# A change to a kernel

A Trainium2 kernel in raw Bass. Each change is traced through the code before it is run; then its result is given, and at the end why.

## The inputs

From the reference program:

~~~python
kernel_name = 'mk_gnn_resnorm_d1_gnn_r32_854637'
_drawn_inputs = setup_inputs
def setup_inputs(seed: int=0):
    np.random.seed(seed)
    _w = jnp.asarray
    def _rec_inputs():
        import jax
        import jax.numpy as jnp
        _gk = jax.random.key(seed)
        x = -0.000202 + 1 * jax.random.normal(jax.random.fold_in(_gk, 1), (50000, 128), jnp.float32)
        src = jax.random.randint(jax.random.fold_in(_gk, 2), (25000,), 0, 50000, jnp.int32)
        dst = jax.random.randint(jax.random.fold_in(_gk, 3), (25000,), 0, 50000, jnp.int32)
        _o = jnp.argsort(dst, stable=True)
        src = src[_o]
        dst = dst[_o]
        edge_attr_128 = -5.16925e-05 + 1.00005 * jax.random.normal(jax.random.fold_in(_gk, 11), (25000, 128), jnp.float32)
        return (x, src, dst, edge_attr_128)
    x, src, dst, edge_attr_128 = _rec_inputs()
    def _L0_gnn_setup():
        import jax, jax.numpy as jnp
        import numpy as np
        N_NODES = 50000
        N_EDGES = 25000
        D = 128
        key = jax.random.key(seed)
        ks = jax.random.split(key, 6)
        node_feat = jax.random.normal(ks[0], (N_NODES, D), dtype=jnp.float32)
        edge_index = jax.random.randint(ks[1], (2, N_EDGES), 0, N_NODES, dtype=jnp.int64)
        edge_attr = jax.random.normal(ks[2], (N_EDGES, D), dtype=jnp.float32)
        W1 = jax.random.normal(ks[3], (D, 2 * D), dtype=jnp.float32) * (1.0 / np.sqrt(D))
        b1 = jnp.zeros((2 * D,), dtype=jnp.float32)
        W2 = jax.random.normal(ks[4], (2 * D, D), dtype=jnp.float32) * (1.0 / np.sqrt(2 * D))
        b2 = jnp.zeros((D,), dtype=jnp.float32)
        return {'node_feat': node_feat, 'edge_index': edge_index, 'edge_attr': edge_attr, 'W1': W1, 'b1': b1, 'W2': W2, 'b2': b2}
    _L0_gnn_all = _L0_gnn_setup()
    _L0_gnn_in = {k: v for k, v in _L0_gnn_all.items() if k in ('W1', 'b1', 'W2', 'b2')}
    del _L0_gnn_all
    return {'x': x, 'src': src, 'dst': dst, 'edge_attr_128': edge_attr_128, 'L0_gnn_W1': _L0_gnn_in['W1'], 'L0_gnn_b1': _L0_gnn_in['b1'], 'L0_gnn_W2': _L0_gnn_in['W2'], 'L0_gnn_b2': _L0_gnn_in['b2']}
def setup_inputs(seed=0):
    import zlib
    import numpy as np
    out = dict(_drawn_inputs(seed))
    spreads = {'L0_gnn_b1': (0.0, 0.1), 'L0_gnn_b2': (0.0, 0.1)}
    factors = {}
    for name, (base, spread) in spreads.items():
        noise = np.random.default_rng([zlib.crc32(name.encode()), seed]).standard_normal(out[name].shape)
        drawn = base * np.exp(spread * noise) if base else spread * noise
        out[name] = jnp.asarray(drawn.astype(out[name].dtype))
    for name, factor in factors.items():
        out[name] = (out[name] * factor).astype(out[name].dtype)
    return out
~~~

## The kernel

This version passes the check below. Parts that the changes do not touch are left out, as marked.

~~~python
import concourse.bass as bass
from concourse import mybir
from contextlib import ExitStack
FP32 = mybir.dt.float32
FP32R = mybir.dt.float32r
INT32 = mybir.dt.int32
ALU = mybir.AluOpType
ACT = mybir.ActivationFunctionType
AX_X = mybir.AxisListType.X
LN_EPS = 1e-5
T = 3
G = 128 * T
BANK_TILES = 4
K = 2
EW = 128
SPLIT = 72
LO = [0, 56]
WP = 72
END_LO, END_WP = 32, 96
BOUNDS = [0, T * SPLIT, G]
FIRST_ROW = 2
LP, LT = 80, 1
ROWS = 125
ENDS_MARKED, ENDS_FOUND, ENDS_CHECKED = 8, 10, 12
ORDER_FOUND, ORDER_CHECKED, LIMITS_CHECKED = 14, 16, 18
TARGETS_FOUND, TARGETS_CHECKED, CHECKED = (20, 22), 26, 30
LAST_DST_AT = 24
POOL_FROM, POOL_BACK = 4, 8
FAR = float(1 << 20)
EB, XB, ZB, YB, SB = 6, 6, 8, 6, 8
X_FIRST, X_AHEAD = 2, 5
GATHER_AHEAD = 4
EA_FIRST, EA_AHEAD = 2, 5
FIRST_GROUPS, FIRST_CHUNKS = 3, 6
FIRST_SELS = [(0, 0, 0, 128), (0, 1, 56, 128),
              (1, 1, 0, 92), (1, 2, 0, 128), (1, 3, 72, 128),
              (2, 2, 0, 56), (2, 3, 0, 128), (2, 4, 16, 128), (2, 5, 88, 128)]
LOWER, LOWER_STEP = T * (56 - 72), T * 72
UPPER, UPPER_STEP, UPPER_CHUNKS = G, T * 92, 3
PARTS = {g: [slice(0, 1), slice(1, 2)] for g in range(FIRST_GROUPS)}
FLAGS = 7 + FIRST_CHUNKS + UPPER_CHUNKS
def partitions(g, c):
    return LP if g == c["LAST"] else 128
def tiles(g, c):
    return LT if g == c["LAST"] else T
def windows(g, c):
    return 1 if g == c["LAST"] else K
def parts(g, c):
    return PARTS.get(g, [slice(0, windows(g, c))])
def parts_to(g, c):
    return sum(len(parts(i, c)) for i in range(g))
def loads_to(slot, g):
    return 16 * len(range(slot, g + 1, EB))
def gathers_to(slot, g, c):
    return 16 * sum(windows(i, c) for i in range(slot, g + 1, EB) if i >= FIRST_GROUPS)
def rows(dram, g, c):
    t = tiles(g, c)
    return dram[g * G:g * G + partitions(g, c) * t, :].rearrange("(p t) d -> p t d", t=t)
def window_start_of(nc, g, c):
    _, starts = nc.values_load_multi_w_load_instructions(
        c["starts_row"][0:1, bass.ds(g - FIRST_ROW, 1), 0:1].rearrange("a g k -> a (g k)"), engines=(mybir.EngineType.SP,),
        min_val=0, max_val=c["LAST_WINDOW"],
        skip_runtime_bounds_check_because="prepare clamps every start to the last window, and sums of row and count are not negative")
    return starts[0]
def start_x(sp, x, g, slot, c):
    sp.dma_start(c["x_sb"][0:partitions(g, c), slot, 0:tiles(g, c), :], rows(x, g, c)).then_inc(c["x_loaded"][slot], 16)
def start_edge_attr(sp, edge_attr, g, first, c):
    n = windows(g, c)
    sp.dma_start(c["pre_msg"][:, g % EB, 0:n, :],
                 edge_attr[bass.ds(first, n * EW), :].rearrange("(k p) d -> p k d", p=EW)).then_inc(c["ea_loaded"][g % EB], 16)
def start_gather(nc, x, g, k, loaded, c):
    index = c["last_pairs"][:, 0:1] if g == c["LAST"] else c["src_of"][:, g - FIRST_ROW, k:k + 1]
    nc.gpsimd.indirect_dma_start(
        out=c["x_src"][:, g % EB, k, :], out_offset=None, in_=x,
        in_offset=bass.IndirectOffsetOnAxis(ap=index, axis=0)).then_inc(loaded, 16)
def start_windows(nc, pairs, c):
    nc.gpsimd.indirect_dma_start(
        out=c["window"][:, :, :].rearrange("g e a -> g (e a)"), out_offset=None, in_=pairs,
        in_offset=bass.IndirectOffsetOnAxis(ap=c["window_start_i"][:, 0:1], axis=0)).then_inc(c["window_loaded"], 16)
def start_first_gather(nc, x, k, c):
    g, place = divmod(k, K)
    nc.gpsimd.indirect_dma_start(
        out=c["x_src"][:, g, place, :], out_offset=None, in_=x,
        in_offset=bass.IndirectOffsetOnAxis(ap=c["first_pairs"][:, k, 0:1], axis=0)).then_inc(c["first_loaded"][2 * g + place], 16)
def select_first(nc, i, c):
    g, k, p0, p1 = FIRST_SELS[i]
    return nc.vector.tensor_scalar(
        c["first_sel"][:, i, :].rearrange("p (t q) -> p t q", t=T)[:, :, p0:p1],
        c["node_in_group"][:, :].rearrange("p (t q) -> p t q", t=T)[:, :, p0:p1],
        c["first_dst"][:, k:k + 1], float(0 - g * G), ALU.subtract, ALU.is_equal).then_inc(c["first_sel_ready"], 1)
def target_nodes(nc, dve, dst_ps, c):
    R = c["R"]
    base = c["node_row"][:, 0, :]
    dve.wait_ge(c["dst_T_ready"], 1)
    nc.vector.tensor_tensor(c["dst_of"][:, :, 0], dst_ps[:, 0, :], base, ALU.subtract)
    nc.vector.scalar_tensor_tensor(c["dst_of"][:, 0:R - 1, 1], dst_ps[:, 1, 0:R - 1], -float(T * LO[1]), base[:, 0:R - 1],
                                   ALU.add, ALU.subtract)
    return nc.vector.scalar_tensor_tensor(c["dst_of"][:, R - 1:R, 1], dst_ps[:, 1, R - 1:R], -float(T * END_LO), base[:, R - 1:R],
                                          ALU.add, ALU.subtract)
def turn_windows(nc, pe, src_ps, dst_ps, c):
    R = c["R"]
    pe.wait_ge(c["window_loaded"], 16)
    for a, ps, ready in ((0, src_ps, c["src_T_ready"]), (1, dst_ps, c["dst_T_ready"])):
        for k in range(K):
            last = nc.tensor.transpose(ps[:, k, :], c["window"][:, k * EW:(k + 1) * EW, a], c["ident"][0:R, 0:R])
        last.then_inc(ready, 1)
def prepare(nc, x, edge_attr, dst, pairs, w1, b1, w2, b2, c, sb, sem):
    edges, = dst.shape
    ROW = edges // ROWS
    R, LAST_WINDOW, HC = c["R"], c["LAST_WINDOW"], c["HC"]
# ... lines 111 to 114 left out
    found_ps = [ps[0:R, 0:ROW + 1] for ps in (prep_ps[0], prep_ps[1], prep_ps[1])]
    starts_ps = prep_ps[0][0:1, 0:R]
    sums_ps = prep_ps[0][0:1, R:R + FLAGS]
    ones_col = sb("ones_col", [128, 1])
    row_of = sb("row_of", [ROWS, 1])
    lowest = sb("lowest", [ROWS, 1])
    first_of = sb("first_of", [ROWS, 1])
    dst_rows = sb("dst_rows", [ROWS, ROW], INT32)
    dst_first = sb("dst_first", [ROWS, 1], INT32)
    dst_prev = sb("dst_prev", [ROWS, ROW], INT32)
    first_pairs, first_dst = c["first_pairs"], c["first_dst"]
    row_steps = sb("row_steps", [ROWS, ROW + 1])
    unsorted = sb("unsorted", [ROWS, ROW - 1])
    node_row = c["node_row"]
    row_before = sb("row_before", [ROWS, K + 1, R])
    before_in_row = sb("before_in_row", [R, K + 1, ROW])
    in_row = sb("in_row", [R, K + 1])
    edge_start = sb("edge_start", [R, K + 1])
    split = sb("split", [R, 1])
    window_start = sb("window_start", [R, 1])
    window_start_i = c["window_start_i"]
    violations = sb("violations", [128, FLAGS])
# ... lines 137 to 139 left out
    dst_least = sb("dst_least", [128, 1])
    table_mark = sb("table_mark", [128, 1])
    dst_loaded = sem("dst_loaded")
    prev_cleared = sem("prev_cleared")
    prev_loaded = sem("prev_loaded")
    first_loaded = sem("first_loaded")
    pairs_loaded = [sem(f"pairs_loaded{i}") for i in range(2)]
    more_pairs_loaded = sem("more_pairs_loaded")
    first_dst_ready = c["first_dst_ready"]
    w1_loaded, w2_loaded = c["w1_loaded"], c["w2_loaded"]
    pool_consts = c["pool_consts"]
    ident_ready = sem("ident_ready")
    vec = sem("vec")
    eps_ready = sem("eps_ready")
    row_steps_ready = sem("row_steps_ready")
    row_before_ready = sem("row_before_ready")
    row_found = sem("row_found")
    start_ready = c["start_ready"]
    starts_ready = sem("starts_ready")
# ... lines 159 to 161 left out
    def prepare_sync(sp):
        sp.dma_start(dst_first[:, :], bass.AP(dst.tensor, 0, [[ROW, ROWS], [1, 1]]),
                     allow_slow_non_contiguous=True).then_inc(first_loaded, 16)
        sp.dma_start(dst_rows[:, :], dst.rearrange("(r e) -> r e", e=ROW)).then_inc(dst_loaded, 16)
        sp.dma_start(dst_prev[1:ROWS, :], dst[0:edges - ROW].rearrange("(r e) -> r e", e=ROW)).then_inc(prev_loaded, 16)
        start_x(sp, x, 0, 0, c)
        start_edge_attr(sp, edge_attr, 0, 0, c)
        sp.dma_start(c["w1_sb"][:, :], w1).then_inc(w1_loaded, 16)
        for h in range(HC):
            sp.dma_start(c["b1_sb"][:, h:h + 1], b1[h * 128:(h + 1) * 128].rearrange("(p a) -> p a", a=1)).then_inc(w1_loaded, 16)
        sp.wait_ge(c["first_loaded"][0], 16)
        start_edge_attr(sp, edge_attr, 1, K * EW, c)
        start_x(sp, x, 1, 1, c)
        sp.dma_start(c["w2_sb"][:, :, :], w2.rearrange("(c p) n -> p c n", p=128)).then_inc(w2_loaded, 16)
        start_edge_attr(sp, edge_attr, 2, 2 * K * EW, c)
        sp.wait_ge(c["window_loaded"], 16)
        start_x(sp, x, 2, 2, c)
        sp.dma_start(b2_sb[:, 0, :], b2.rearrange("(a n) -> a n", a=1).to_broadcast([128, b2.shape[0]])).then_inc(c["b2_loaded"], 16)
    def prepare_gpsimd(pool):
# ... lines 181 to 186 left out
        nc.gpsimd.memset(ident[:, :], 0.0).then_inc(pool_consts, 1)
        pool.wait_ge(pool_consts, 4)
        nc.gpsimd.affine_select(out=ident[:, :], in_=ident[:, :], compare_op=ALU.not_equal, fill=1.0,
                                base=0, pattern=[[-1, 128]], channel_multiplier=1).then_inc(ident_ready, 1)
# ... lines 191 to 193 left out
                       allow_small_or_imprecise_dtypes=True).then_inc(pool_consts, 1)
        nc.gpsimd.iota(c["upper"][:, :], pattern=[[UPPER_STEP, UPPER_CHUNKS]], base=UPPER, channel_multiplier=0,
                       allow_small_or_imprecise_dtypes=True).then_inc(pool_consts, 1)
        for k in range(2):
            pool.wait_ge(pairs_loaded[k], 16)
            start_first_gather(nc, x, k, c)
        pool.wait_ge(more_pairs_loaded, 16)
        start_first_gather(nc, x, 2, c)
        start_first_gather(nc, x, 3, c)
        pool.wait_ge(start_ready, 1)
        start_windows(nc, pairs, c)
        start_first_gather(nc, x, 4, c)
# ... lines 206 to 211 left out
    def done(ins):
        chain[0] += 1
        ins.then_inc(vec, 1)
        return chain[0]
    def link(dve, ins):
        dve.wait_ge(vec, done(ins))
    def count_before(dve, k, i):
        dve.wait_ge(row_found, i + 1)
        return done(nc.vector.tensor_scalar(before_in_row[:, k, :], found_ps[k][:, 1:ROW + 1], range_node[:, k:k + 1], None,
                                            ALU.is_lt, ALU.add, accum_out=in_row[:, k:k + 1]))
    counted = [0, 0, 0, 0]
    def count_starts(dve):
        counted[0] = count_before(dve, 0, 0)
        counted[1] = count_before(dve, 1, 1)
    def first_edges(dve):
        dve.wait_ge(vec, counted[0])
        counted[2] = done(nc.vector.tensor_scalar(edge_start[:, 0:1], found_ps[0][:, 0:1], in_row[:, 0:1], float(EW), ALU.add, ALU.add))
    def split_edges(dve):
        dve.wait_ge(vec, counted[1])
        dve.wait_ge(vec, counted[2])
        counted[3] = done(nc.vector.scalar_tensor_tensor(split[:, :], found_ps[1][:, 0:1], in_row[:, 1:2], edge_start[:, 0:1], ALU.add, ALU.min))
    def start_edges(dve):
        dve.wait_ge(vec, counted[3])
        nc.vector.tensor_scalar(window_start_i[:, :], split[:, :], float(LAST_WINDOW), 0.0, ALU.min, ALU.max).then_inc(start_ready, 1)
        nc.vector.tensor_scalar(window_start[:, :], split[:, :], float(LAST_WINDOW), 0.0, ALU.min, ALU.max).then_inc(starts_ready, 1)
    def mark_ends(dve):
        nc.vector.tensor_scalar(row_before[:, K, :], node_row[0:ROWS, K, :], first_of[:, 0:1], None,
                                ALU.is_gt).then_inc(row_before_ready, 1)
    def check_ends(dve):
        dve.wait_ge(vec, count_before(dve, K, K))
        link(dve, nc.vector.tensor_tensor(edge_start[:, K:K + 1], found_ps[K][:, 0:1], in_row[:, K:K + 1], ALU.add))
        nc.vector.scalar_tensor_tensor(violations[0:R, 0:1], edge_start[:, K:K + 1], -float((K - 1) * EW), window_start[:, :],
                                       ALU.add, ALU.is_gt)
    def find_order(dve):
        link(dve, nc.vector.tensor_tensor(unsorted[:, :], dst_rows[:, 0:ROW - 1], dst_rows[:, 1:ROW], ALU.is_gt))
    def check_order(dve):
        nc.vector.reduce_max(violations[0:ROWS, 1:2], unsorted[:, :], AX_X)
        nc.vector.tensor_tensor(violations[0:ROWS, 2:3], dst_prev[:, ROW - 1:ROW], dst_rows[:, 0:1], ALU.is_gt)
    def check_limits(dve):
        nc.vector.tensor_tensor(violations[0:R, 3:4], edge_start[:, K:K + 1], most[:, :], ALU.is_gt)
        nc.vector.tensor_tensor(violations[0:R, 4:5], edge_start[:, K:K + 1], least[:, :], ALU.is_lt)
        nc.vector.tensor_tensor(violations[:, 7:7 + FIRST_CHUNKS], first_dst[:, :], c["lower"][:, :], ALU.is_lt)
        nc.vector.tensor_tensor(violations[:, 7 + FIRST_CHUNKS:FLAGS], first_dst[:, 0:UPPER_CHUNKS], c["upper"][:, :],
                                ALU.is_ge).then_inc(flags_ready, 1)
    def find_targets(dve, k):
        if k == 0:
            link(dve, nc.vector.tensor_reduce(dst_most[:, :], c["dst_of"][:, :, 0], AX_X, ALU.max))
        else:
            link(dve, nc.vector.tensor_reduce(dst_least[:, :], c["dst_of"][:, :, 1], AX_X, ALU.min))
    def check_targets(dve):
        nc.vector.tensor_scalar(violations[:, 5:6], dst_most[:, :], float(BOUNDS[1]) - 0.5, None, ALU.is_gt)
        nc.vector.tensor_scalar(violations[:, 6:7], dst_least[:, :], -0.5, None, ALU.is_lt).then_inc(flags_ready, 1)
    def set_general(dve):
        dve.wait_ge(flags_summed, 1)
        nc.vector.reduce_max(c["general"][:, :], sums_ps, AX_X)
    def find_ends(pe):
        pe.wait_ge(row_before_ready, 2)
        nc.tensor.matmul(found_ps[K], row_before[:, K, :], row_steps[:, :], start=True, stop=True).then_inc(row_found, 1)
    def sum_flags(pe):
        pe.wait_ge(flags_ready, 2)
        pe.wait_ge(c["src_of_ready"], 1)
        nc.tensor.matmul(sums_ps, ones_col[:, :], violations[:, :], start=True, stop=True).then_inc(flags_summed, 1)
    def prepare_vector(dve):
        nc.vector.memset(dst_prev[0:1, :], 0).then_inc(prev_cleared, 1)
        nc.vector.memset(eps_col[:, :], LN_EPS).then_inc(eps_ready, 1)
        nc.vector.memset(ones_col[:, :], 1.0)
        nc.vector.memset(violations[:, :], 0.0)
        link(dve, nc.vector.memset(most[:, :], FAR))
        nc.vector.memset(most[0:1, :], float((FIRST_CHUNKS - 1) * EW))
        dve.wait_ge(pool_consts, 1)
        nc.vector.tensor_scalar(lowest[:, :], row_of[:, :], FAR, -1.0, ALU.mult, ALU.add)
        link(dve, nc.vector.memset(row_steps[:, 0:1], float(ROW)))
        nc.vector.memset(row_steps[0:1, 0:1], -float(EW))
        dve.wait_ge(pool_consts, 2)
        for k in range(1, K + 1):
            last = nc.vector.tensor_scalar(node_row[:, k, :], node_row[:, k, :], float(BOUNDS[k]), None, ALU.add)
        link(dve, last)
        dve.wait_ge(pool_consts, 3)
        for k in range(1, K + 1):
            last = nc.vector.tensor_scalar(range_node[:, k:k + 1], range_node[:, k:k + 1], float(BOUNDS[k]), None, ALU.add)
        link(dve, last)
        nc.vector.tensor_scalar(least[:, :], range_node[:, K:K + 1], c["LAST"] * G - 0.5, float(edges - 2 * EW), ALU.is_gt, ALU.mult)
        dve.wait_ge(first_loaded, 16)
        link(dve, nc.vector.tensor_tensor(first_of[:, :], dst_first[:, :], lowest[:, :], ALU.min))
        nc.vector.tensor_scalar(row_before[:, 0:K, :], node_row[0:ROWS, 0:K, :], first_of[:, 0:1], None,
                                ALU.is_gt).then_inc(row_before_ready, 1)
        dve.wait_ge(dst_loaded, 16)
        dve.wait_ge(prev_loaded, 16)
        dve.wait_ge(prev_cleared, 1)
        nc.vector.tensor_tensor(row_steps[:, 1:ROW + 1], dst_rows[:, :], dst_prev[:, :], ALU.subtract).then_inc(row_steps_ready, 1)
        dve.wait_ge(pool_consts, 5)
        dve.wait_ge(first_dst_ready, 1)
        select_first(nc, 0, c)
        select_first(nc, 1, c)
    def prepare_scalar(act):
        for k in range(2):
            act.dma_start(first_pairs[:, k, :], pairs[k * EW:(k + 1) * EW, :]).then_inc(pairs_loaded[k], 16)
        act.dma_start(first_pairs[:, 2:FIRST_CHUNKS, :], pairs[2 * EW:FIRST_CHUNKS * EW, :].rearrange("(k p) a -> p k a", p=EW),
                      allow_slow_non_contiguous=True).then_inc(more_pairs_loaded, 16)
        act.wait_ge(eps_ready, 1)
        nc.scalar.activation(table_mark[:, :], eps_col[:, :], ACT.Sqrt)
        for k in range(2):
            act.wait_ge(pairs_loaded[k], 16)
        nc.scalar.activation(first_dst[:, 0:2], first_pairs[:, 0:2, 1], ACT.Copy).then_inc(first_dst_ready, 1)
        act.wait_ge(more_pairs_loaded, 16)
        nc.scalar.activation(first_dst[:, 2:FIRST_CHUNKS], first_pairs[:, 2:FIRST_CHUNKS, 1], ACT.Copy).then_inc(first_dst_ready, 1)
    def prepare_tensor(pe):
        pe.wait_ge(ident_ready, 1)
        keep_busy(5, 128)
        pe.wait_ge(row_before_ready, 1)
        pe.wait_ge(row_steps_ready, 1)
        for k in range(K):
            nc.tensor.matmul(found_ps[k], row_before[:, k, :], row_steps[:, :], start=True, stop=True).then_inc(row_found, 1)
        pe.wait_ge(c["x_loaded"][0], 16)
        for t in range(T):
            nc.tensor.matmul(c["hT_ps"][:, t, :], c["x_sb"][:, 0, t, :], ident[:, :], is_transpose=True,
                             start=(t == 0), stop=False, skip_group_check=True)
        keep_busy(1, 256)
    def keep_busy(times, columns):
        for _ in range(times):
            nc.tensor.matmul(c["h1T_ps"][0].rearrange("p t n -> p (t n)")[:, 0:columns], ident[:, :],
                             ident[:, :] if columns == 128 else c["x_sb"][:, 0, 0:2, :].rearrange("p t d -> p (t d)"),
                             start=True, stop=True)
    def turn_starts(pe):
        pe.wait_ge(starts_ready, 1)
        nc.tensor.matmul(starts_ps, window_start[:, 0:1], ident[0:R, 0:R], start=True, stop=True).then_inc(starts_summed, 1)
    return dict(sync=prepare_sync, gpsimd=prepare_gpsimd, vector=prepare_vector, scalar=prepare_scalar, tensor=prepare_tensor,
                keep_busy=keep_busy, turn_starts=turn_starts, count_starts=count_starts, first_edges=first_edges,
                split_edges=split_edges, start_edges=start_edges, mark_ends=mark_ends, find_ends=find_ends, check_ends=check_ends,
                find_order=find_order, check_order=check_order, check_limits=check_limits, find_targets=find_targets,
                check_targets=check_targets, set_general=set_general, sum_flags=sum_flags)
def main_path(nc, x, pairs, edge_attr, out, c, sb, sem, checks):
    D = x.shape[1]
    GROUPS, LAST, HC = c["GROUPS"], c["LAST"], c["HC"]
# ... lines 346 to 349 left out
    R, END = c["R"], LAST - 1
# ... lines 351 to 353 left out
    def sum_bank(g):
        return bank_of[g].rearrange("p (t n) -> p t n", t=BANK_TILES) if g in bank_of else hT_ps
# ... lines 356 to 393 left out
    def inside(g):
        return 0 <= g < GROUPS
    def main_sync(sp):
        def load_x(g):
            if g >= XB:
                sp.wait_ge(z_ready, g - XB + 1)
            start_x(sp, x, g, g % XB, c)
        def load_ea(g):
            first = c["EDGES"] - EW if g == LAST else window_start_of(nc, g, c)
            if g >= EB:
                sp.wait_ge(msg_lo_ready, parts_to(g - EB + 1, c))
            start_edge_attr(sp, edge_attr, g, first, c)
        def store(g):
            if g < LAST - 3:
                sp.wait_ge(y_ready, g + 1)
                if g >= POOL_FROM:
                    sp.wait_ge(y_tile_ready, g - POOL_FROM + 1)
            else:
                sp.wait_ge(y_pool_ready, g - (LAST - 3) + 1)
            if g >= LAST - 2:
                sp.wait_ge(y_act_ready, g - (LAST - 2) + 1)
            sp.dma_start(rows(out, g, c), y[:, g % YB, :, :]).then_inc(out_stored[g % YB], 16)
# ... lines 416 to 433 left out
        def third_tile(g):
            pool.wait_ge(shift_ready, g + 1)
            pool.wait_ge(out_stored[g % YB], (g // YB) * 16)
            nc.gpsimd.tensor_scalar(y[:, g % YB, 2, :], z[:, g % ZB, 2, :], rstd[:, g % SB, 2:3], shift[:, g % SB, 2:3],
                                    ALU.mult, ALU.add).then_inc(y_tile_ready, 1)
# ... lines 439 to 458 left out
    def main_vector(dve):
# ... lines 460 to 476 left out
        def edge_attr_there(g):
            dve.wait_ge(ea_loaded[g % EB], loads_to(g % EB, g))
        def add_edge_attr(g, i=0):
            ks = parts(g, c)[i]
            if g <= FIRST_GROUPS:
                edge_attr_there(g)
            if g < FIRST_GROUPS:
                dve.wait_ge(c["first_loaded"][2 * g + i], 16)
            else:
                dve.wait_ge(xsrc_loaded[g % EB], gathers_to(g % EB, g, c))
            nc.vector.tensor_tensor(pre_msg[:, g % EB, ks, :], pre_msg[:, g % EB, ks, :], x_src[:, g % EB, ks, :],
                                    ALU.add).then_inc(sum_ready, 1)
        def low_part(g, i=0):
            ks = parts(g, c)[i]
            dve.wait_ge(msg_hi_ready, parts_to(g, c) + i + 1)
            nc.vector.scalar_tensor_tensor(msg_lo[:, g % EB, ks, :], pre_msg[:, g % EB, ks, :], 0.0,
                                           msg_hi[:, g % EB, ks, :].bitcast(FP32), ALU.max, ALU.subtract).then_inc(msg_lo_ready, 1)
        def add_bias(g):
            p, n = partitions(g, c), tiles(g, c)
            if g == 0:
                dve.wait_ge(c["b2_loaded"], 16)
            dve.wait_ge(h2_summed, g + 1)
            nc.vector.tensor_tensor(h2[0:p, g % 2, 0:n, :], h2_ps[g % 2][0:p, 0:n, :], b2_sb[0:p, :, :].to_broadcast([p, n, D]),
                                    ALU.add).then_inc(h2_ready, 1)
        def z_free(g):
            if g >= ZB:
                dve.wait_ge(y_ready, g - ZB + 1)
                if g - ZB >= POOL_FROM:
                    dve.wait_ge(y_tile_ready, g - ZB - POOL_FROM + 1)
        def add_x(g):
            p, n = partitions(g, c), tiles(g, c)
            dve.wait_ge(h2_ready, g + 1)
            nc.vector.scalar_tensor_tensor(z[0:p, g % ZB, 0:n, :], h2[0:p, g % 2, 0:n, :], 0.0, x_sb[0:p, g % XB, 0:n, :],
                                           ALU.max, ALU.add).then_inc(z_ready, 1)
        def statistics(g):
            p = partitions(g, c)
            dve.wait_ge(z_ready, g + 1)
            for t in range(tiles(g, c)):
                last = nc.vector.bn_stats(stats[0:p, g % SB, t, :], z[0:p, g % ZB, t, :])
            last.then_inc(stats_ready, 1)
        def aggregate(g):
            p = partitions(g, c)
            dve.wait_ge(stats_ready, g + 1)
            for t in range(tiles(g, c)):
                if t == 1 and g >= 1 and inside(g + 3):
                    edge_attr_there(g + 3)
                last = nc.vector.bn_aggr(mean_var[0:p, g % SB, t, :], stats[0:p, g % SB, t, :])
            last.then_inc(var_ready, 1)
        def reciprocal(g):
            p, n = partitions(g, c), tiles(g, c)
            dve.wait_ge(std_ready, g + 1)
            nc.vector.reciprocal(rstd[0:p, g % SB, 0:n], std[0:p, g % SB, 0:n]).then_inc(rstd_ready, 1)
        def shifts(g):
            p, n = partitions(g, c), tiles(g, c)
            dve.wait_ge(rstd_ready, g + 1)
            nc.vector.scalar_tensor_tensor(shift[0:p, g % SB, 0:n], mean_var[0:p, g % SB, 0:n, 0], -1.0, rstd[0:p, g % SB, 0:n],
                                           ALU.mult, ALU.mult).then_inc(shift_ready, 1)
        def normal_tile(g, t):
            p = partitions(g, c)
            dve.wait_ge(shift_ready, g + 1)
            dve.wait_ge(out_stored[g % YB], (g // YB) * 16)
            return nc.vector.tensor_scalar(y[0:p, g % YB, t, :], z[0:p, g % ZB, t, :], rstd[0:p, g % SB, t:t + 1],
                                           shift[0:p, g % SB, t:t + 1], ALU.mult, ALU.add)
        checks["count_starts"](dve)
        checks["first_edges"](dve)
        add_edge_attr(0, 0)
        checks["split_edges"](dve)
        dve.wait_ge(c["first_dst_ready"], 2)
        select_first(nc, 2, c)
        checks["start_edges"](dve)
        low_part(0, 0)
        add_edge_attr(0, 1)
        select_first(nc, 3, c)
        low_part(0, 1)
# ... lines 551 to 625 left out
        def source_nodes():
            act.wait_ge(c["src_T_ready"], 1)
            nc.scalar.activation(src_of[:, :, :].rearrange("p r k -> p k r"), src_ps, ACT.Copy).then_inc(c["src_of_ready"], 1)
        def high_part(g, i=0):
            ks = parts(g, c)[i]
            act.wait_ge(sum_ready, parts_to(g, c) + i + 1)
            nc.scalar.activation(msg_hi[:, g % EB, ks, :], pre_msg[:, g % EB, ks, :], ACT.Relu).then_inc(msg_hi_ready, 1)
        def copy_hT(g):
            p, n = partitions(g, c), tiles(g, c)
            act.wait_ge(hT_summed, g + 1)
            nc.scalar.activation(hT[:, 0:n, 0:p], sum_bank(g)[:, 0:n, 0:p], ACT.Copy).then_inc(hT_copied, 1)
        def hidden(g, h):
            p, n = partitions(g, c), tiles(g, c)
            act.wait_ge(h1_summed, g * HC + h + 1)
            nc.scalar.activation(h1T[:, h, 0:n, 0:p], h1T_ps[h][:, 0:n, 0:p], ACT.Relu, bias=b1_sb[:, h:h + 1]).then_inc(h1_ready, 1)
        def deviation(g):
            p, n = partitions(g, c), tiles(g, c)
            act.wait_ge(var_ready, g + 1)
            nc.scalar.activation(std[0:p, g % SB, 0:n], mean_var[0:p, g % SB, 0:n, 1], ACT.Sqrt, bias=eps_col[0:p, :]).then_inc(std_ready, 1)
        def y_free(g):
            if g >= YB:
                act.wait_ge(out_stored[g % YB], (g // YB) * 16)
        def normalize(g, t):
            p = partitions(g, c)
            if t == 0:
                act.wait_ge(shift_ready, g + 1)
            elif t == T - 1 and g < LAST - 3:
                y_free(g + 1)
            return nc.scalar.activation(y[0:p, g % YB, t, :], z[0:p, g % ZB, t, :], ACT.Identity,
                                        bias=shift[0:p, g % SB, t:t + 1], scale=rstd[0:p, g % SB, t:t + 1])
# ... lines 656 to 708 left out
    def main_tensor(pe):
        def turn_x(g):
            p = partitions(g, c)
            pe.wait_ge(x_loaded[g % XB], (g // XB + 1) * 16)
            for t in range(tiles(g, c)):
                if t == 1 and g >= FIRST_GROUPS:
                    pe.wait_ge(sel_ready, g - FIRST_GROUPS + 1)
                nc.tensor.matmul(sum_bank(g)[:, t, 0:p], x_sb[0:p, g % XB, t, :], ident[0:p, 0:p], is_transpose=True,
                                 start=(t == 0), stop=False, skip_group_check=True)
# ... lines 718 to 733 left out
        def sum_first(i, final=False, fill=False):
            g, k, p0, p1 = FIRST_SELS[i]
            cols = c["first_sel"][:, i, :].rearrange("p (t q) -> p t q", t=T)[:, :, p0:p1]
            pe.wait_ge(c["first_sel_ready"], i + 1)
            pe.wait_ge(msg_hi_ready, k + 1)
            nc.tensor.matmul(sum_bank(g)[:, 0:T, p0:p1], msg_hi[:, k // K, k % K, :], cols, start=False, stop=False,
                             skip_group_check=True)
            if fill:
                checks["keep_busy"](1, 256)
            pe.wait_ge(msg_lo_ready, k + 1)
            last = nc.tensor.matmul(sum_bank(g)[:, 0:T, p0:p1], msg_lo[:, k // K, k % K, :], cols, start=False, stop=final,
                                    skip_group_check=True)
            if final:
                last.then_inc(hT_summed, 1)
        def hidden_sum(g):
            p, n = partitions(g, c), tiles(g, c)
            pe.wait_ge(hT_copied, g + 1)
            for h in range(HC):
                if h == 1 and inside(g - 2):
                    pe.wait_ge(h2_ready, g - 1)
                nc.tensor.matmul(h1T_ps[h][:, 0:n, 0:p], w1_sb[:, h * 128:(h + 1) * 128], hT[:, 0:n, 0:p],
                                 start=True, stop=True).then_inc(h1_summed, 1)
        def output_sum(g, h):
            p = partitions(g, c)
            pe.wait_ge(h1_ready, g * HC + h + 1)
            for t in range(tiles(g, c)):
                last = nc.tensor.matmul(h2_ps[g % 2][0:p, t, :], h1T[:, h, t, 0:p], w2_sb[:, h, :],
                                        start=(h == 0 and t == 0), stop=(h == HC - 1), skip_group_check=True)
            if h == HC - 1:
                last.then_inc(h2_summed, 1)
# ... lines 764 to 772 left out
        pe.wait_ge(c["w2_loaded"], 16)
        output_sum(0, 0)
        sum_first(4, final=True)
        output_sum(0, 1)
        pe.wait_ge(c["starts_row_ready"], 1)
        turn_windows(nc, pe, src_ps, dst_ps, c)
        hidden_sum(1)
        turn_x(2)
        for i in range(5, 8):
            sum_first(i)
# ... lines 783 to 802 left out
def stores_landed(sp, c):
    for slot in range(YB):
        sp.wait_ge(c["out_stored"][slot], 16 * len(range(slot, c["GROUPS"], YB)))
def general_path(nc, x, pairs, edge_attr, out, h_dram, c, sb, sem):
    nodes, D = x.shape
    edges = edge_attr.shape[0]
    HC = c["w2_sb"].shape[1]
    ET = 125
    NT = 125
    EDGE_TILES, NODE_TILES = edges // ET, nodes // NT
    assert EDGE_TILES * ET == edges and NODE_TILES * NT == nodes
    SKIP = float(1 << 20)
# ... lines 815 to 823 left out
    before = sb("g_before", [ET, ET])
# ... lines 825 to 848 left out
    dst_f_ready = sem("g_dst_f_ready")
# ... lines 850 to 876 left out
    with nc.Block(no_gpsimd_drain=True) as block:
# ... lines 878 to 881 left out
            def load_edges(first):
                sp.dma_start(src_dst[:, :], pairs[bass.ds(first, ET), :]).then_inc(edges_loaded, 16)
                sp.dma_start(ea[:, :], edge_attr[bass.ds(first, ET), :]).then_inc(edges_loaded, 16)
# ... lines 885 to 889 left out
            def load_nodes(first):
                sp.dma_start(x_sb[:, :], x[bass.ds(first, NT), :]).then_inc(tile_loaded, 16)
                sp.dma_start(h_sb[:, :], h_dram[bass.ds(first, NT), :]).then_inc(tile_loaded, 16)
# ... lines 893 to 910 left out
            def mark(done):
                pool.wait_ge(marks, done)
                nc.gpsimd.tensor_tensor(pool_mark[:, 1:2], pool_mark[:, 0:1], pool_mark[:, 0:1], ALU.add).then_inc(marks, 1)
# ... lines 914 to 968 left out
        def _(act):
            with act.Fori(0, NODE_TILES) as i:
                n = i + 1
                act.wait_ge(hT_ready, n)
                nc.scalar.activation(hT[:, :], hT_ps[:, 0, 0:NT], ACT.Copy).then_inc(hT_copied, 1)
                act.wait_ge(h1_summed, n)
                for k in range(HC):
                    last = nc.scalar.activation(h1T[:, k, :], h1_ps[:, k, 0:NT], ACT.Relu, bias=c["b1_sb"][:, k:k + 1])
                last.then_inc(h1_ready, 1)
                act.wait_ge(var_ready, n)
                nc.scalar.activation(std[:, :], mean_var[:, 1:2], ACT.Sqrt, bias=c["eps_col"][0:NT, :]).then_inc(std_ready, 1)
        @block.tensor
        def _(pe):
            with pe.Fori(0, EDGE_TILES) as i:
                n = i + 1
                pe.wait_ge(dst_f_ready, n)
                nc.tensor.matmul(dst_row_ps[0:ET, 0:ET], dst_col_f[:, 0:1].to_broadcast([ET, ET]), c["ident"][0:ET, 0:ET],
                                 start=True, stop=True).then_inc(dst_row_ready, 1)
                pe.wait_ge(same_ready, n)
                pe.wait_ge(msg_ready, n)
                nc.tensor.matmul(msg_ps[0:ET, 0:D], same[:, :], msg[:, :], start=True, stop=True).then_inc(msg_summed, 1)
            with pe.Fori(0, NODE_TILES) as i:
                n = i + 1
                pe.wait_ge(tile_loaded, n * 32)
                nc.tensor.transpose(hT_ps[:, 0, 0:NT], h_sb[:, :], c["ident"][0:NT, 0:NT]).then_inc(hT_ready, 1)
                pe.wait_ge(hT_copied, n)
                for k in range(HC):
# ... lines 996 to 1001 left out
def gnn_resnorm_kernel(nc, x, dst, pairs, edge_attr, w1, b1, w2, b2, out, h_dram):
    nodes, D = x.shape
    edges = edge_attr.shape[0]
    hidden = w1.shape[1]
    HC = hidden // 128
    GROUPS = -(-nodes // G)
    assert D == 128 and HC * 128 == hidden and nodes == (GROUPS - 1) * G + LP * LT
    R = GROUPS - 1 - FIRST_ROW
    ctx = ExitStack()
    with ctx:
        def sb(name, shape, dt=FP32):
            return ctx.enter_context(nc.sbuf_tensor(name, shape, dt))
        def pb(name, shape, dt=FP32):
            return ctx.enter_context(nc.psum_tensor(name, shape, dt))
        def sem(name):
            return ctx.enter_context(nc.semaphore(name))
        c = dict(
            GROUPS=GROUPS, LAST=GROUPS - 1, R=R, EDGES=edges, LAST_WINDOW=edges - K * EW, HC=HC,
# ... lines 1020 to 1028 left out
            node_row=sb("node_row", [128, K + 1, R]),
            first_pairs=sb("first_pairs", [EW, FIRST_CHUNKS, 2], INT32),
            first_dst=sb("first_dst", [EW, FIRST_CHUNKS]),
# ... lines 1032 to 1039 left out
            first_sel_ready=sem("first_sel_ready"),
            flags_ready=sem("flags_ready"),
            first_dst_ready=sem("first_dst_ready"),
            range_node=sb("range_node", [R, K + 1]),
            window=sb("window", [R, K * EW, 2]),
            src_of=sb("src_of", [128, R, K], INT32),
            dst_of=sb("dst_of", [128, R, K]),
# ... lines 1047 to 1078 left out
        with nc.Block(no_gpsimd_drain=True) as block:
            @block.sync
            def _(sp):
                first["sync"](sp)
                then["sync"](sp)
            @block.gpsimd
            def _(pool):
                first["gpsimd"](pool)
                then["gpsimd"](pool)
            @block.vector
            def _(dve):
                first["vector"](dve)
                then["vector"](dve)
            @block.scalar
            def _(act):
                first["scalar"](act)
                then["scalar"](act)
            @block.tensor
            def _(pe):
                first["tensor"](pe)
                then["tensor"](pe)
# ... lines 1100 to 1103 left out
                def _(sp):
                    stores_landed(sp, c)
        with nc.Else():
            general_path(nc, x, pairs, edge_attr, out, h_dram, c, sb, sem)
def kernel(**inputs):
# ... lines 1109 to 1124 left out
    for name, a in laid.items():
        a = _np.ascontiguousarray(a)
        arrays[f"in_{name}_dram"] = a
        args.append(nc.dram_tensor(f"in_{name}_dram", a.shape, _mybir.dt.from_np(a.dtype), kind="ExternalInput").ap())
    shape = inputs["x"].shape
    out = nc.dram_tensor("out_dram", shape, _mybir.dt.float32, kind="ExternalOutput").ap()
    h_dram = nc.dram_tensor("h_dram", shape, _mybir.dt.float32, kind="Internal").ap()
# ... lines 1132 to 1135 left out
~~~

## The check

Each version is built for the chip and then run in the instruction-level simulator with its race detector on. The run must end, and the outputs must be finite and agree with the reference within bounds. A version can fail by a data race, a semaphore race, a deadlock, NaN or inf, wrong values, a read of memory that it has not written, or a refusal by the build. The simulator fills memory that was never written with NaN and refuses most reads of bytes that still belong to an earlier tile. The race detector takes semaphore waits and drains, with what follows from them, as order. Queue order serves between TensorE's matmuls and transposes, except in the row-tile case below; on another engine it does not order a compute instruction's write after an earlier compute instruction's read, whatever the distance. It also counts as data races, when nothing orders them, two engines on one PSUM bank and 32-partition quadrant, reads included; two matmuls from different row tiles of one tiling mode into one bank and quadrant; and two Pool instructions in which different Q7 cores both read or both write the same 16 partitions, the cores being counted from each operand's start partition. A wait on an engine's compute instruction covers its earlier compute instructions. Most reads of SBUF or PSUM bytes last written under another tensor's name are refused, padding included.

## Change 1, to the kernel above

~~~diff
--- before.py
+++ after.py
@@ -118,15 +118,18 @@
     ones_col = sb("ones_col", [128, 1])
     row_of = sb("row_of", [ROWS, 1])
     lowest = sb("lowest", [ROWS, 1])
+    highest = sb("highest", [ROWS, 1])
     first_of = sb("first_of", [ROWS, 1])
+    next_of = sb("next_of", [ROWS, 1])
     dst_rows = sb("dst_rows", [ROWS, ROW], INT32)
     dst_first = sb("dst_first", [ROWS, 1], INT32)
-    dst_prev = sb("dst_prev", [ROWS, ROW], INT32)
+    dst_next = sb("dst_next", [ROWS, 1], INT32)
     first_pairs, first_dst = c["first_pairs"], c["first_dst"]
-    row_steps = sb("row_steps", [ROWS, ROW + 1])
+    dst_rows_f = sb("dst_rows_f", [ROWS, ROW + 1])
     unsorted = sb("unsorted", [ROWS, ROW - 1])
     node_row = c["node_row"]
     row_before = sb("row_before", [ROWS, K + 1, R])
+    row_holds = sb("row_holds", [ROWS, K + 1, R])
     before_in_row = sb("before_in_row", [R, K + 1, ROW])
     in_row = sb("in_row", [R, K + 1])
     edge_start = sb("edge_start", [R, K + 1])
@@ -140,10 +143,10 @@
     dst_least = sb("dst_least", [128, 1])
     table_mark = sb("table_mark", [128, 1])
     dst_loaded = sem("dst_loaded")
-    prev_cleared = sem("prev_cleared")
-    prev_loaded = sem("prev_loaded")
+    next_cleared = sem("next_cleared")
+    next_loaded = sem("next_loaded")
     first_loaded = sem("first_loaded")
-    pairs_loaded = [sem(f"pairs_loaded{i}") for i in range(2)]
+    pairs_loaded = sem("pairs_loaded")
     more_pairs_loaded = sem("more_pairs_loaded")
     first_dst_ready = c["first_dst_ready"]
     w1_loaded, w2_loaded = c["w1_loaded"], c["w2_loaded"]
@@ -151,8 +154,9 @@
     ident_ready = sem("ident_ready")
     vec = sem("vec")
     eps_ready = sem("eps_ready")
-    row_steps_ready = sem("row_steps_ready")
-    row_before_ready = sem("row_before_ready")
+    dst_f_ready = sem("dst_f_ready")
+    row_of_ready = sem("row_of_ready")
+    row_holds_ready = sem("row_holds_ready")
     row_found = sem("row_found")
     start_ready = c["start_ready"]
     starts_ready = sem("starts_ready")
@@ -162,10 +166,12 @@
     def prepare_sync(sp):
         sp.dma_start(dst_first[:, :], bass.AP(dst.tensor, 0, [[ROW, ROWS], [1, 1]]),
                      allow_slow_non_contiguous=True).then_inc(first_loaded, 16)
+        sp.wait_ge(next_cleared, 1)
+        sp.dma_start(dst_next[0:ROWS - 1, :], bass.AP(dst.tensor, ROW, [[ROW, ROWS - 1], [1, 1]]),
+                     allow_slow_non_contiguous=True).then_inc(next_loaded, 16)
         sp.dma_start(dst_rows[:, :], dst.rearrange("(r e) -> r e", e=ROW)).then_inc(dst_loaded, 16)
-        sp.dma_start(dst_prev[1:ROWS, :], dst[0:edges - ROW].rearrange("(r e) -> r e", e=ROW)).then_inc(prev_loaded, 16)
+        start_edge_attr(sp, edge_attr, 0, 0, c)
         start_x(sp, x, 0, 0, c)
-        start_edge_attr(sp, edge_attr, 0, 0, c)
         sp.dma_start(c["w1_sb"][:, :], w1).then_inc(w1_loaded, 16)
         for h in range(HC):
             sp.dma_start(c["b1_sb"][:, h:h + 1], b1[h * 128:(h + 1) * 128].rearrange("(p a) -> p a", a=1)).then_inc(w1_loaded, 16)
@@ -194,9 +200,9 @@
                        allow_small_or_imprecise_dtypes=True).then_inc(pool_consts, 1)
         nc.gpsimd.iota(c["upper"][:, :], pattern=[[UPPER_STEP, UPPER_CHUNKS]], base=UPPER, channel_multiplier=0,
                        allow_small_or_imprecise_dtypes=True).then_inc(pool_consts, 1)
-        for k in range(2):
-            pool.wait_ge(pairs_loaded[k], 16)
-            start_first_gather(nc, x, k, c)
+        pool.wait_ge(pairs_loaded, 16)
+        start_first_gather(nc, x, 0, c)
+        start_first_gather(nc, x, 1, c)
         pool.wait_ge(more_pairs_loaded, 16)
         start_first_gather(nc, x, 2, c)
         start_first_gather(nc, x, 3, c)
@@ -220,9 +226,8 @@
         return done(nc.vector.tensor_scalar(before_in_row[:, k, :], found_ps[k][:, 1:ROW + 1], range_node[:, k:k + 1], None,
                                             ALU.is_lt, ALU.add, accum_out=in_row[:, k:k + 1]))
     counted = [0, 0, 0, 0]
-    def count_starts(dve):
-        counted[0] = count_before(dve, 0, 0)
-        counted[1] = count_before(dve, 1, 1)
+    def count_start(dve, k):
+        counted[k] = count_before(dve, k, k)
     def first_edges(dve):
         dve.wait_ge(vec, counted[0])
         counted[2] = done(nc.vector.tensor_scalar(edge_start[:, 0:1], found_ps[0][:, 0:1], in_row[:, 0:1], float(EW), ALU.add, ALU.add))
@@ -235,18 +240,19 @@
         nc.vector.tensor_scalar(window_start_i[:, :], split[:, :], float(LAST_WINDOW), 0.0, ALU.min, ALU.max).then_inc(start_ready, 1)
         nc.vector.tensor_scalar(window_start[:, :], split[:, :], float(LAST_WINDOW), 0.0, ALU.min, ALU.max).then_inc(starts_ready, 1)
     def mark_ends(dve):
-        nc.vector.tensor_scalar(row_before[:, K, :], node_row[0:ROWS, K, :], first_of[:, 0:1], None,
-                                ALU.is_gt).then_inc(row_before_ready, 1)
+        link(dve, nc.vector.tensor_scalar(row_before[:, K, :], node_row[0:ROWS, K, :], first_of[:, 0:1], None, ALU.is_gt))
+        nc.vector.scalar_tensor_tensor(row_holds[:, K, :], node_row[0:ROWS, K, :], next_of[:, 0:1], row_before[:, K, :],
+                                       ALU.is_le, ALU.mult).then_inc(row_holds_ready, 1)
     def check_ends(dve):
         dve.wait_ge(vec, count_before(dve, K, K))
         link(dve, nc.vector.tensor_tensor(edge_start[:, K:K + 1], found_ps[K][:, 0:1], in_row[:, K:K + 1], ALU.add))
         nc.vector.scalar_tensor_tensor(violations[0:R, 0:1], edge_start[:, K:K + 1], -float((K - 1) * EW), window_start[:, :],
                                        ALU.add, ALU.is_gt)
     def find_order(dve):
-        link(dve, nc.vector.tensor_tensor(unsorted[:, :], dst_rows[:, 0:ROW - 1], dst_rows[:, 1:ROW], ALU.is_gt))
+        link(dve, nc.vector.tensor_tensor(unsorted[:, :], dst_rows_f[:, 1:ROW], dst_rows_f[:, 2:ROW + 1], ALU.is_gt))
     def check_order(dve):
         nc.vector.reduce_max(violations[0:ROWS, 1:2], unsorted[:, :], AX_X)
-        nc.vector.tensor_tensor(violations[0:ROWS, 2:3], dst_prev[:, ROW - 1:ROW], dst_rows[:, 0:1], ALU.is_gt)
+        nc.vector.tensor_tensor(violations[0:ROWS, 2:3], dst_rows_f[:, ROW:ROW + 1], next_of[:, :], ALU.is_gt)
     def check_limits(dve):
         nc.vector.tensor_tensor(violations[0:R, 3:4], edge_start[:, K:K + 1], most[:, :], ALU.is_gt)
         nc.vector.tensor_tensor(violations[0:R, 4:5], edge_start[:, K:K + 1], least[:, :], ALU.is_lt)
@@ -265,14 +271,14 @@
         dve.wait_ge(flags_summed, 1)
         nc.vector.reduce_max(c["general"][:, :], sums_ps, AX_X)
     def find_ends(pe):
-        pe.wait_ge(row_before_ready, 2)
-        nc.tensor.matmul(found_ps[K], row_before[:, K, :], row_steps[:, :], start=True, stop=True).then_inc(row_found, 1)
+        pe.wait_ge(row_holds_ready, 2)
+        nc.tensor.matmul(found_ps[K], row_holds[:, K, :], dst_rows_f[:, 0:ROW + 1], start=True, stop=True).then_inc(row_found, 1)
     def sum_flags(pe):
         pe.wait_ge(flags_ready, 2)
         pe.wait_ge(c["src_of_ready"], 1)
         nc.tensor.matmul(sums_ps, ones_col[:, :], violations[:, :], start=True, stop=True).then_inc(flags_summed, 1)
     def prepare_vector(dve):
-        nc.vector.memset(dst_prev[0:1, :], 0).then_inc(prev_cleared, 1)
+        nc.vector.memset(dst_next[:, :], 0).then_inc(next_cleared, 1)
         nc.vector.memset(eps_col[:, :], LN_EPS).then_inc(eps_ready, 1)
         nc.vector.memset(ones_col[:, :], 1.0)
         nc.vector.memset(violations[:, :], 0.0)
@@ -280,8 +286,8 @@
         nc.vector.memset(most[0:1, :], float((FIRST_CHUNKS - 1) * EW))
         dve.wait_ge(pool_consts, 1)
         nc.vector.tensor_scalar(lowest[:, :], row_of[:, :], FAR, -1.0, ALU.mult, ALU.add)
-        link(dve, nc.vector.memset(row_steps[:, 0:1], float(ROW)))
-        nc.vector.memset(row_steps[0:1, 0:1], -float(EW))
+        nc.vector.tensor_scalar(highest[:, :], row_of[:, :], -(ROWS - 1.5), FAR, ALU.add, ALU.mult)
+        nc.vector.tensor_scalar(dst_rows_f[:, 0:1], row_of[:, :], float(ROW), -float(EW), ALU.mult, ALU.add).then_inc(row_of_ready, 1)
         dve.wait_ge(pool_consts, 2)
         for k in range(1, K + 1):
             last = nc.vector.tensor_scalar(node_row[:, k, :], node_row[:, k, :], float(BOUNDS[k]), None, ALU.add)
@@ -293,35 +299,36 @@
         nc.vector.tensor_scalar(least[:, :], range_node[:, K:K + 1], c["LAST"] * G - 0.5, float(edges - 2 * EW), ALU.is_gt, ALU.mult)
         dve.wait_ge(first_loaded, 16)
         link(dve, nc.vector.tensor_tensor(first_of[:, :], dst_first[:, :], lowest[:, :], ALU.min))
-        nc.vector.tensor_scalar(row_before[:, 0:K, :], node_row[0:ROWS, 0:K, :], first_of[:, 0:1], None,
-                                ALU.is_gt).then_inc(row_before_ready, 1)
-        dve.wait_ge(dst_loaded, 16)
-        dve.wait_ge(prev_loaded, 16)
-        dve.wait_ge(prev_cleared, 1)
-        nc.vector.tensor_tensor(row_steps[:, 1:ROW + 1], dst_rows[:, :], dst_prev[:, :], ALU.subtract).then_inc(row_steps_ready, 1)
+        link(dve, nc.vector.tensor_scalar(row_before[:, 0:K, :], node_row[0:ROWS, 0:K, :], first_of[:, 0:1], None, ALU.is_gt))
+        dve.wait_ge(pairs_loaded, 16)
+        nc.vector.tensor_copy(first_dst[:, 0:2], first_pairs[:, 0:2, 1]).then_inc(first_dst_ready, 1)
         dve.wait_ge(pool_consts, 5)
         dve.wait_ge(first_dst_ready, 1)
         select_first(nc, 0, c)
+        dve.wait_ge(next_loaded, 16)
+        link(dve, nc.vector.tensor_tensor(next_of[:, :], dst_next[:, :], highest[:, :], ALU.max))
+        nc.vector.scalar_tensor_tensor(row_holds[:, 0:K, :], node_row[0:ROWS, 0:K, :], next_of[:, 0:1], row_before[:, 0:K, :],
+                                       ALU.is_le, ALU.mult).then_inc(row_holds_ready, 1)
         select_first(nc, 1, c)
     def prepare_scalar(act):
-        for k in range(2):
-            act.dma_start(first_pairs[:, k, :], pairs[k * EW:(k + 1) * EW, :]).then_inc(pairs_loaded[k], 16)
+        act.dma_start(first_pairs[:, 0:2, :], pairs[0:2 * EW, :].rearrange("(k p) a -> p k a", p=EW),
+                      allow_slow_non_contiguous=True).then_inc(pairs_loaded, 16)
         act.dma_start(first_pairs[:, 2:FIRST_CHUNKS, :], pairs[2 * EW:FIRST_CHUNKS * EW, :].rearrange("(k p) a -> p k a", p=EW),
                       allow_slow_non_contiguous=True).then_inc(more_pairs_loaded, 16)
         act.wait_ge(eps_ready, 1)
         nc.scalar.activation(table_mark[:, :], eps_col[:, :], ACT.Sqrt)
-        for k in range(2):
-            act.wait_ge(pairs_loaded[k], 16)
-        nc.scalar.activation(first_dst[:, 0:2], first_pairs[:, 0:2, 1], ACT.Copy).then_inc(first_dst_ready, 1)
+        act.wait_ge(dst_loaded, 16)
+        nc.scalar.activation(dst_rows_f[:, 1:ROW + 1], dst_rows[:, :], ACT.Copy).then_inc(dst_f_ready, 1)
         act.wait_ge(more_pairs_loaded, 16)
         nc.scalar.activation(first_dst[:, 2:FIRST_CHUNKS], first_pairs[:, 2:FIRST_CHUNKS, 1], ACT.Copy).then_inc(first_dst_ready, 1)
     def prepare_tensor(pe):
         pe.wait_ge(ident_ready, 1)
-        keep_busy(5, 128)
-        pe.wait_ge(row_before_ready, 1)
-        pe.wait_ge(row_steps_ready, 1)
+        keep_busy(6, 128)
+        pe.wait_ge(dst_f_ready, 1)
+        pe.wait_ge(row_of_ready, 1)
+        pe.wait_ge(row_holds_ready, 1)
         for k in range(K):
-            nc.tensor.matmul(found_ps[k], row_before[:, k, :], row_steps[:, :], start=True, stop=True).then_inc(row_found, 1)
+            nc.tensor.matmul(found_ps[k], row_holds[:, k, :], dst_rows_f[:, 0:ROW + 1], start=True, stop=True).then_inc(row_found, 1)
         pe.wait_ge(c["x_loaded"][0], 16)
         for t in range(T):
             nc.tensor.matmul(c["hT_ps"][:, t, :], c["x_sb"][:, 0, t, :], ident[:, :], is_transpose=True,
@@ -336,7 +343,7 @@
         pe.wait_ge(starts_ready, 1)
         nc.tensor.matmul(starts_ps, window_start[:, 0:1], ident[0:R, 0:R], start=True, stop=True).then_inc(starts_summed, 1)
     return dict(sync=prepare_sync, gpsimd=prepare_gpsimd, vector=prepare_vector, scalar=prepare_scalar, tensor=prepare_tensor,
-                keep_busy=keep_busy, turn_starts=turn_starts, count_starts=count_starts, first_edges=first_edges,
+                keep_busy=keep_busy, turn_starts=turn_starts, count_start=count_start, first_edges=first_edges,
                 split_edges=split_edges, start_edges=start_edges, mark_ends=mark_ends, find_ends=find_ends, check_ends=check_ends,
                 find_order=find_order, check_order=check_order, check_limits=check_limits, find_targets=find_targets,
                 check_targets=check_targets, set_general=set_general, sum_flags=sum_flags)
@@ -537,14 +544,15 @@
             dve.wait_ge(out_stored[g % YB], (g // YB) * 16)
             return nc.vector.tensor_scalar(y[0:p, g % YB, t, :], z[0:p, g % ZB, t, :], rstd[0:p, g % SB, t:t + 1],
                                            shift[0:p, g % SB, t:t + 1], ALU.mult, ALU.add)
-        checks["count_starts"](dve)
+        checks["count_start"](dve, 0)
+        add_edge_attr(0, 0)
+        checks["count_start"](dve, 1)
         checks["first_edges"](dve)
-        add_edge_attr(0, 0)
+        low_part(0, 0)
         checks["split_edges"](dve)
         dve.wait_ge(c["first_dst_ready"], 2)
         select_first(nc, 2, c)
         checks["start_edges"](dve)
-        low_part(0, 0)
         add_edge_attr(0, 1)
         select_first(nc, 3, c)
         low_part(0, 1)
@@ -773,9 +781,9 @@
         pe.wait_ge(c["w2_loaded"], 16)
         output_sum(0, 0)
         sum_first(4, final=True)
-        output_sum(0, 1)
         pe.wait_ge(c["starts_row_ready"], 1)
         turn_windows(nc, pe, src_ps, dst_ps, c)
+        output_sum(0, 1)
         hidden_sum(1)
         turn_x(2)
         for i in range(5, 8):
~~~

### Trace

1. The hunks in order:
- Buffers: `highest`, `next_of`, `dst_next`, `dst_rows_f` and `row_holds` are added; `dst_prev` and `row_steps` go.
- Semaphores: `next_*` replaces `prev_*`, `pairs_loaded` becomes one semaphore, and `dst_f_ready`, `row_of_ready` and `row_holds_ready` are new.
- SP loads `dst_next` after `next_cleared`; edge_attr 0 now precedes x 0.
- Pool waits once for both first pair chunks.
- `count_starts` is split in two.
- `mark_ends`, `find_order`, `check_order` and `find_ends` use the new buffers.
- DVE setup computes `highest`, `next_of`, `row_holds` and `first_dst[:, 0:2]`.
- ACT loads both pair chunks in one DMA and converts `dst_rows`; it no longer converts the first two `first_dst` columns.
- PE multiplies `row_holds` by `dst_rows_f`.
- In the main path, DVE's first steps are interleaved differently, and `turn_windows` precedes `output_sum(0, 1)`.

2. Does the one-row formulation give the same numbers? ROW = 25000/125 = 200. `lowest` is -1 at row 0 and at least 1048575 elsewhere, so `first_of[0]` is -1 and the rest are the rows' first targets. This assumes `row_of` holds the row number, as both forms use it; its iota is left out. `highest` is (r - 123.5)·2^20: negative up to row 123 and 524288 at row 124. So `next_of[r]` equals `first_of[r+1]` through row 123, and the last row has no practical limit. For sorted targets, node > `first_of[r]` and node <= `next_of[r]` hold for exactly one row. At r = 0, 60 and 124, column 0 gives -128, 11872 and 24672. The old sum of -128 at row 0 plus 200 for each later row gives the same. Columns 1 to 200 give that row's targets, and the printed `is_lt` count is unchanged in meaning. The numbers agree.

3. Are the new buffers written before being read? `memset(dst_next[:, :], 0)` raises `next_cleared`, and SP waits for 1 before its DMA writes rows 0 to 123. Row 124 keeps zero. DVE waits `next_loaded` 16 before the max. `lowest` and `highest` precede the links after the node_row loop, whose wait covers them. `row_before` is linked before `row_holds`, and `next_of` is linked too. In `mark_ends`, the new link orders the K slice. Those reads close.

4. Is `dst_rows_f` complete when PE uses it? DVE writes column 0 and raises `row_of_ready`; ACT writes columns 1 to 200 after `dst_loaded` and raises `dst_f_ready`. PE waits for both and for `row_holds_ready` 1. `find_order` on DVE has no direct wait on ACT, but `count_before` waits `row_found`, raised by a PE matmul after `dst_f_ready`. Slices 1:200 and 2:201 each have 199 columns, matching `unsorted`. This closes too.

5. PSUM and the reordered DVE steps: `count_start(0)` reads `prep_ps[0]`, while the second matmul writes `prep_ps[1]`. `split_edges` still waits counted[1] and counted[2]. `find_ends` waits `row_holds_ready` 2, which the K-slice instruction in `mark_ends` raises; the place of that call is left out. `low_part(0, 0)` needs `msg_hi_ready` 1, which ACT raises after the preceding `add_edge_attr(0, 0)`; ACT's call order is left out, but nothing printed makes it wait on a later DVE step.

6. Can `turn_windows` before `output_sum(0, 1)` hang? It needs `starts_row_ready` and `window_loaded`. Pool issues the window gather after `start_ready`, from `start_edges`, which does not need `output_sum(0, 1)`. The producer of `starts_row_ready` and the banks of `src_ps` and `dst_ps` lie in left-out lines; no failure follows from what is printed.

7. Are the new operands legal? ACT Copy from int32 to fp32 SBUF was already the form for `first_dst`. `tensor_copy` of `first_pairs[:, 0:2, 1]` reads SBUF and converts to fp32; the Trainium skill's VectorE page says integers are converted to fp32, exact below 2^24, and node ids are below 50000. The `scalar_tensor_tensor` operands all start at partition 0, so no quadrant mismatch arises. Growth is only a few KiB per partition at most.

8. Do the pair loads keep their semaphores? One ACT DMA fills `[:, 0:2, :]` and raises `pairs_loaded` by 16; Pool and DVE each wait for 16. `more_pairs_loaded` is untouched. No mixing there.

9. Who raises `first_dst_ready`? Before, ACT made both increments in queue order: first columns 0:2, then 2:6. Value 1 could therefore mean only the first two columns. Now DVE runs `nc.vector.tensor_copy(first_dst[:, 0:2], ...).then_inc(first_dst_ready, 1)`, and ACT separately runs `nc.scalar.activation(first_dst[:, 2:FIRST_CHUNKS], ...).then_inc(first_dst_ready, 1)`. Between the copy and `select_first(nc, 0, c)`, DVE has `dve.wait_ge(first_dst_ready, 1)`.

10. Is ACT's increment ordered after DVE's wait? ACT waits only `eps_ready`, `dst_loaded` and `more_pairs_loaded`. `eps_ready` comes from DVE's second instruction; `dst_loaded` depends on `next_cleared`, from its first. Nothing ACT awaits follows the `tensor_copy`. DVE also waits `first_loaded`, pool constants and `pairs_loaded` before the copy. A schedule with both later ACT inputs ready early lets ACT raise the count 0 to 1; DVE's wait then passes while its copy is in flight.

11. Does queue order cover that read? `select_first(0)` takes `first_dst[:, 0:1]` as a per-partition scalar, just written by the `tensor_copy`. The Trainium skill's VectorE page states that a same-engine read-after-write without a semaphore is unsafe, with a per-partition scalar read stale. `dve.wait_ge(pool_consts, 5)` does not wait for the copy. Hence the wait for 1 is the only guard, and either engine's increment can satisfy it. The later wait for 2 is sound because it needs both increments, but it comes after `select_first` 0 and 1.

12. Weighing: arithmetic, new reads and PSUM use close. The fault is the shared `first_dst_ready`: a wait for 1 with two unordered increments from DVE and ACT. The ambiguity exists in the order relation on every schedule; stale data for `select_first(0)` is the consequence only on some, so a reported data race ranks second. The forecast is a semaphore race.

Verdict before the run: it fails with a semaphore race (chance of passing: 6 in 100).

### Result

The version failed with a semaphore race.

~~~text
SemaphoreRace: Activation (I-6403) increments semaphore 103:first_dst_ready from 1 to 2 and is not ordered after DVE (I-3198)'s wait for it >= 1, which can be met by DVE (I-3195) (incremented it to 1) and also by this update: on hardware the wait may pass after either.
~~~

## Trying a fix

Steps 9 to 12 found this fault: Activation (I-6403) is the copy of columns 2 to 5, DVE (I-3195) the `tensor_copy`, and DVE (I-3198) the wait for 1. ACT's increment has to follow DVE's; a wait on ACT supplies that order and leaves the total of 2 that `main_vector` awaits.

~~~diff
--- before.py
+++ after.py
@@ -321,4 +321,5 @@
         nc.scalar.activation(dst_rows_f[:, 1:ROW + 1], dst_rows[:, :], ACT.Copy).then_inc(dst_f_ready, 1)
         act.wait_ge(more_pairs_loaded, 16)
+        act.wait_ge(first_dst_ready, 1)
         nc.scalar.activation(first_dst[:, 2:FIRST_CHUNKS], first_pairs[:, 2:FIRST_CHUNKS, 1], ACT.Copy).then_inc(first_dst_ready, 1)
     def prepare_tensor(pe):
~~~

Count 1 can now come only from DVE's `tensor_copy`, because ACT's increment follows a wait on it; count 2 still means both pieces. The new wait cannot close a cycle in the printed lines: the copy needs `first_loaded`, pool constants and `pairs_loaded`, whose DMA ACT issued earlier. The remaining risk is a fault hidden so far, above all in the PSUM banks of `turn_windows`, now ahead of `output_sum(0, 1)` and its wait on `h1_ready`; those banks are not printed. Passing is likely. Chance of passing: 82 in 100.

The patched version passed the check.

The run confirms that the added ACT wait removes the reported race and that no other fault shows; the patched version was not run on a chip. The patch cures the fault but adds more order than the data need: columns 2 to 5 now wait for DVE's copy of columns 0 and 1, giving up that overlap. A separate semaphore for ACT's Copy, with DVE waiting on it in place of its wait for 2 before `select_first(nc, 2, c)`, would be another mend; any other wait on `first_dst_ready` in the left-out lines would have to be checked.

## Why change 1 failed

An increment that a wait did not count is safe when it is ordered after that wait, or after the increments that the wait counted. ACT's increment was ordered after neither DVE's wait for 1 nor DVE's own increment. Before the change ACT made both increments, and its queue is strict FIFO, so 1 meant columns 0:2.

On a chip the early wait could let `select_first(nc, 0, c)` read a stale per-partition scalar, as step 11 argues. That outcome was not run.

The trace in hindsight. Steps 9 to 11 decided it, and they hold. Recounted: `highest` at row 124 is 524288, column 0 at rows 60 and 124 is 11872 and 24672, and the order slices hold 199 columns.

The message confirms step 10's missing order. Steps 5 and 6 left ACT's call order, the place of `mark_ends`, the producer of `starts_row_ready` and the banks of `src_ps` and `dst_ps` to left-out lines; the patched version keeps those changes and passed the check. The stale scalar of step 11 is not shown by either run.

To carry over. When an increment of a counted semaphore moves to another engine, check each wait for a lower count: if two engines' unordered increments can each meet it, the count no longer says whose data is ready.
